# A change to a kernel

A Trainium2 kernel in raw Bass. Each change is traced through the code before it is run; then its result is given, and at the end why.

## The inputs

From the reference program:

~~~python
kernel_name = 'mk_decoder_preln_d2_seqx_r8_17c77f'
~~~

The reference program's inputs, by name, type and shape:

~~~text
x: float32 [32, 128, 128]
ctx_2048: float32 [32, 128, 256]
mask_BxS2_fk1: float32 [32, 128]
mask_BxS2_if0: int32 [32, 128]
L0_attn_w_qkv: float32 [8, 16, 48]
L0_attn_w_proj: float32 [8, 16, 16]
L0_attn_b_proj: float32 [128]
L0_xattn_W_src: float32 [256, 256]
L0_xattn_b_src: float32 [256]
L0_xattn_W_tgt: float32 [128, 128]
L0_xattn_b_tgt: float32 [128]
L0_xattn_W_out: float32 [128, 256]
L0_xattn_b_out: float32 [128]
L0_ffn_gate_W: float32 [128, 8]
L0_ffn_gate_b: float32 [8]
L0_ffn_W1: float32 [8, 128, 256]
L0_ffn_b1: float32 [8, 256]
L0_ffn_W2: float32 [8, 256, 128]
L0_ffn_b2: float32 [8, 128]
L0_ffn_ln_gamma: float32 [128]
L0_ffn_ln_beta: float32 [128]
L1_attn_W_in: float32 [548, 128]
L1_attn_conv_w: float32 [288, 4]
L1_attn_conv_b: float32 [288]
L1_attn_dt_bias: float32 [4]
L1_attn_A_log: float32 [4]
L1_attn_D: float32 [4]
L1_attn_norm_w: float32 [256]
L1_attn_W_out: float32 [128, 256]
L1_xattn_W_in: float32 [128, 128]
L1_xattn_b_in: float32 [128]
L1_xattn_g_res: float32 [128]
L1_xattn_g_init: float32 [256]
L1_ffn_U1: float32 [128, 32]
L1_ffn_V1: float32 [32, 512]
L1_ffn_b1: float32 [512]
L1_ffn_U2: float32 [512, 32]
L1_ffn_V2: float32 [32, 128]
L1_ffn_b2: float32 [128]
~~~

## The kernel

This version passes the check below. Parts that the changes do not touch are left out, as marked.

~~~python
from contextlib import ExitStack
import numpy as np
import concourse.bass as bass
from concourse import mybir
F32 = mybir.dt.float32
BF16 = mybir.dt.bfloat16
I32 = mybir.dt.int32
U32 = mybir.dt.uint32
ACT = mybir.ActivationFunctionType
ALU = mybir.AluOpType
AX = mybir.AxisListType
B, S, D, DC = 32, 128, 128, 256
G = 4
NG = B // G
GT = G * S
# ... lines 16 to 18 left out
E, HID = 8, 256
EC = HID // 128
DI, NS, HM, HP = 256, 16, 4, 64
TAPS = 4
# ... lines 23 to 36 stand in the diff
def places(cols):
    at, out = 0, {}
    for name, n in cols:
        out[name] = (at, at + n)
        at += n
    return out, at
# ... lines 43 to 52 stand in the diff
            return stack.enter_context(nc.sbuf_tensor(name, shape, dt))
        by_sem = []
        def sem(name, n=1):
            s = stack.enter_context(nc.semaphore(name))
            by_sem.append((s, n))
            return s
        def counter(g):
            def at(s, c):
                n = [k for t, k in by_sem if t is s][0]
                return g * n + c
            return at
        bank = [stack.enter_context(nc.psum_tensor(f"bank{i}", [128, 512], F32)) for i in range(8)]
        FB, BB = bank[0:4], bank[4:8]
        def seqs(b):
            return b[:, :].rearrange("p (b c) -> p b c", b=G)
        def cols(b):
            return slice(128 * b, 128 * b + 128)
# ... lines 70 to 76 stand in the diff
        tri = sb("tri", [128, 128])
        after = sb("after", [128, 128])
        tri_bf = sb("tri_bf", [128, 128], BF16)
        decay = sb("decay", [128, 128])
# ... lines 81 to 87 stand in the diff
        neg_a = sb("neg_a", [128, HM])
        gb = sb("gb", [128, 128])
        woutn = sb("woutn", [128, 2, 128])
        winn = sb("winn", [128, 128])
        def w(name, k=None, n=128):
            a, b = W_AT[name]
            return W[:, a:b] if k is None else W[:, a + k * n:a + (k + 1) * n]
        def wp(name, k=0):
            return WP[:, P_AT[name][0] + k:P_AT[name][0] + k + 1]
        def wr(name):
# ... lines 98 to 100 left out
        X = sb("X", [128, G, D])
# ... lines 102 to 115 left out
        PT = sb("PT", [128, 2, 4, 128])
        base = PT[:, 0, 0, :]
# ... lines 118 to 132 left out
        lsh = sb("lsh", [128, G, E])
        lex = sb("lex", [128, G, E])
# ... lines 135 to 140 stand in the diff
        OH = sb("OH", [128, G, 128], BF16)
        bnd = sb("bnd", [128, G, 128], BF16)
        csq = SM[:].rearrange("p a b c -> p (a b) c").rearrange("p (b k) c -> p b (k c)", k=2)
        css = sb("css", [128, G])
        cr = sb("cr", [128, G])
        XL = sb("XL", [128, G, D])
# ... lines 147 to 159 stand in the diff
        X3 = sb("X3", [128, G, D])
        xp = sb("xp", [128, 3, G, S + TAPS - 1])
        u = sb("u", [128, 3, G, S])
        th = sb("th", [128, 3, G, S])
        xs = sb("xs", [128, 2, G, S])
# ... lines 165 to 173 left out
        R = RE[:, 0:2, :].rearrange("p b (h t) -> p b h t", h=HM)
# ... lines 175 to 184 left out
        X4 = f1
        X4b = sb("X4b", [128, G, D])
        q6 = sb("q6", [128, G])
# ... lines 188 to 196 stand in the diff
        x_loaded, c_loaded, m_loaded, l_loaded, mt_loaded, stored = (
            sem(n, 16) for n in ("x_loaded", "c_loaded", "m_loaded", "l_loaded", "mt_loaded", "stored"))
        class Norms:
            def __init__(self, part, n):
# ... lines 201 to 208 left out
                self.xn_ready = sem(part + "_xn_ready", n)
                self.xt_psum = sem(part + "_xt_psum", 3)
                self.xt_ready = sem(part + "_xt_ready", 3)
        NF, NB = Norms("front", 3), Norms("back", 4)
# ... lines 213 to 222 left out
        neg_ready, bm_ready = sem("neg_ready"), sem("bm_ready")
        k1_psum, k1_ready, q1_psum, q1_ready = (sem(n, 2) for n in ("k1_psum", "k1_ready", "q1_psum", "q1_ready"))
# ... lines 225 to 241 stand in the diff
        conv_step, th_ready, bc_ready, xs_ready = sem("conv_step", 12), sem("th_ready", 3), sem("bc_ready", 2), sem("xs_ready", 2)
# ... lines 243 to 253 left out
        qf_psum, qf_ready, x6_psum, x6_ready = sem("qf_psum"), sem("qf_ready"), sem("x6_psum"), sem("x6_ready")
# ... lines 255 to 264 left out
        def run(engine, front, back):
# ... lines 266 to 268 left out
            alone(back(NG - 1), BACK_STAGES)
# ... lines 270 to 276 stand in the diff
                sp.dma_start(X[:], x_t[:, bass.ds(g * G, G), :]).then_inc(x_loaded, 16)
            def load_rest(g):
                sp.dma_start(C[:], c_t[:, bass.ds(g * G, G), :]).then_inc(c_loaded, 16)
                sp.dma_start(MT[:], m_t[:, bass.ds(g * G, G)]).then_inc(mt_loaded, 16)
                sp.dma_start(MB[:], mask[bass.ds(g * G, G), :].unsqueeze(0).broadcast_to([128, G, S])
                             ).then_inc(m_loaded, 16)
                sp.dma_start(LT[:], l_t[:, bass.ds(g * G, G)]).then_inc(l_loaded, 16)
            def load_next(g):
                at = counter(g)
                sp.wait_ge(NF.xn_ready, at(NF.xn_ready, 1))
# ... lines 287 to 303 left out
        def _(pool):
            pg = nc.gpsimd
            nconst = [0]
            def const(ins):
                nconst[0] += 1
                ins.then_inc(const_pool, 1)
                pool.wait_ge(const_pool, nconst[0])
# ... lines 311 to 314 left out
            for out_, step, sign, op in ((ident, 1, -1, ALU.is_equal), (tri, 1, -1, ALU.is_ge),
                                         (tri_bf, 1, -1, ALU.is_ge), (after, -1, 1, ALU.is_gt)):
                const(pg.affine_select(out=out_[:], in_=ones, pattern=[[step, 128]], compare_op=op,
                                       fill=0.0, base=0, channel_multiplier=sign))
            const(pg.iota(iota_row[:], pattern=[[1, 128]], base=0, channel_multiplier=0,
                          allow_small_or_imprecise_dtypes=True))
            const(pg.iota(iota_part1[:], pattern=[[0, 1]], base=1, channel_multiplier=1,
                          allow_small_or_imprecise_dtypes=True))
            const(pg.iota(base, pattern=[[1, 128]], base=0, channel_multiplier=-1,
                          allow_small_or_imprecise_dtypes=True))
            const(pg.tensor_scalar(base, base, 0.0, None, ALU.max))
            const(pg.memset(decay[:], float(-np.expm1(-PATCH_EPS))))
# ... lines 327 to 340 stand in the diff
                pool.wait_ge(N.ve_ready, at(N.ve_ready, k + 1))
                return pg.tensor_tensor(N.rstd[:], N.vs[:], halfneg[:, 0:G], ALU.pow)
            def front(g, first):
                at, prev = counter(g), counter(g - 1)
                pool.wait_ge(x_loaded, at(x_loaded, 16))
                pg.tensor_tensor(xb[:], X[:], over_g(wr("bproj")), ALU.add).then_inc(xb_ready, 1)
                inverse_std(at, NF, 0).then_inc(NF.rstd_ready, 1)
# ... lines 348 to 352 left out
                pg.tensor_tensor(cr[:], css[:], eps[:, 0:G], ALU.add).then_inc(cr_ready, 1)
                pool.wait_ge(cr_ready, at(cr_ready, 1))
                pg.tensor_tensor(cr[:], cr[:], halfneg[:, 0:G], ALU.pow).then_inc(cr_ready, 1)
# ... lines 356 to 358 left out
                pg.tensor_tensor(X1b[:], X1[:], over_g(wr("bout")), ALU.add).then_inc(xb_ready, 1)
                inverse_std(at, NF, 1).then_inc(NF.rstd_ready, 1)
# ... lines 361 to 363 left out
                if not first:
# ... lines 365 to 375 stand in the diff
                yield
                inverse_std(at, NB, 1).then_inc(NB.rstd_ready, 1)
                for _ in range(6):
                    yield
                pool.wait_ge(dA_ready, at(dA_ready, 1))
                for b in range(G):
                    if b >= 2:
                        pool.wait_ge(seg_psum, at(seg_psum, b - 1))
                    pg.tensor_tensor(R[:, b % 2, :, :], tri[:, :].unsqueeze(1).broadcast_to([128, HM, 128]),
                                     dA[:, b, :].unsqueeze(2).broadcast_to([128, HM, 128]),
                                     ALU.mult).then_inc(r_ready, 1)
# ... lines 387 to 406 left out
                pg.tensor_tensor(q6[:], NB.rstd[:], NB.rstd[:], ALU.mult).then_inc(r6_step, 1)
                pool.wait_ge(r6_step, at(r6_step, 2))
                pg.tensor_tensor(NB.vs[:], q6[:], NB.mv[:, :, 1], ALU.mult).then_inc(r6_step, 1)
                pool.wait_ge(r6_step, at(r6_step, 3))
                pg.tensor_tensor(q6[:], NB.vs[:], eps[:, 0:G], ALU.add).then_inc(r6_step, 1)
                pool.wait_ge(r6_step, at(r6_step, 4))
                pg.tensor_tensor(q6[:], q6[:], halfneg[:, 0:G], ALU.pow).then_inc(r6_step, 1)
                pool.wait_ge(r6_step, at(r6_step, 5))
                pg.tensor_tensor(NB.rstd[:], NB.rstd[:], q6[:], ALU.mult).then_inc(NB.rstd_ready, 1)
                for _ in range(4):
                    yield
# ... lines 418 to 430 stand in the diff
                def copy_xt(k, src, dst=XT):
                    act.wait_ge(NF.xt_psum, at(NF.xt_psum, k + 1))
                    ac.copy(dst[:], src[:, :]).then_inc(NF.xt_ready, 1)
                def exps(j0, n, scale):
                    for t in range(n + 3):
                        j = t - 2
                        if 0 <= j < n:
# ... lines 438 to 440 left out
                            ac.activation(PT[:, j % 2, :, :], FB[2][:, :], ACT.Exp, scale=scale).then_inc(pt_ready, 1)
# ... lines 442 to 461 left out
                ac.copy(AT[:], FB[2][:, :]).then_inc(at_ready, 1)
# ... lines 463 to 472 left out
                ac.copy(AT[:], FB[0][:, :]).then_inc(at_ready, 1)
                yield
# ... lines 475 to 482 stand in the diff
                ac.activation(lex[:], lsh[:], ACT.Exp).then_inc(lex_ready, 1)
# ... lines 484 to 489 left out
                if not first:
                    act.wait_ge(x5_psum, prev(x5_psum, 1))
                ac.copy(dp[:], seqs(FB[1])).then_inc(dp_ready, 1)
                yield
            def back(g):
                at = counter(g)
# ... lines 496 to 516 stand in the diff
                yield
# ... lines 518 to 521 left out
                ac.copy(xp[0:64, 2, :, TAPS - 1:], seqs(BB[2])[0:64]).then_inc(xp_ready, 1)
                yield
                for k in range(2):
                    act.wait_ge(xp_psum, at(xp_psum, k + 2))
                    ac.copy(xp[:, k, :, TAPS - 1:], seqs(BB[k])).then_inc(xp_ready, 1)
                act.wait_ge(dt_step, at(dt_step, 2))
                ac.activation(dte[:], dta[:], ACT.Exp).then_inc(dte_ready, 1)
# ... lines 529 to 572 left out
                for k in range(4):
                    act.wait_ge(hf_psum, at(hf_psum, k + 1))
                    ac.activation(HF[:, k, :], BB[k % 3][:, :], ACT.Gelu_apprx_tanh,
                                  bias=wp("bff1", k)).then_inc(hf_ready, 1)
# ... lines 577 to 580 left out
            run(act, front, back)
# ... lines 582 to 588 stand in the diff
            v.tensor_scalar(gb[:], wr("ginit"), float(np.exp(-PATCH_EPS)), None, ALU.mult).then_inc(const_vec, 1)
            dve.wait_ge(const_act, 1)
            v.tensor_scalar(neg_a[:], neg_a[:], -1.0, None, ALU.mult).then_inc(const_vec, 1)
            dve.wait_ge(const_vec, 5)
            dve.wait_ge(const_pool, N_CONST)
            carried = [0]
            def carry():
                k = carried[0] % 32
                carried[0] += 1
                v.memset(mark[:, k:k + 1], 0.0)
            def statistics(at, N, k, src):
                for b in range(G):
                    v.bn_stats(N.bst[:, b, :], src[:, b, :]).then_inc(N.bn_done, 1)
# ... lines 602 to 612 left out
            def front(g, first):
                at, prev = counter(g), counter(g - 1)
                links = [0]
                def link(ins):
                    links[0] += 1
                    ins.then_inc(link_sem, 1)
                    dve.wait_ge(link_sem, at(link_sem, links[0]))
# ... lines 620 to 630 left out
                def maxima(j0, n):
                    for t in range(n + 3):
                        if t < n:
# ... lines 634 to 637 left out
                            v.tensor_reduce(m, sc, AX.X, ALU.max).then_inc(max_ready, 1)
# ... lines 639 to 641 left out
                            v.tensor_tensor(SM[:, t % 2, :, :], sc, m.unsqueeze(2).broadcast_to([128, 4, 128]),
                                            ALU.subtract).then_inc(sm_ready, 1)
# ... lines 644 to 649 stand in the diff
                v.tensor_scalar(negrow[:], MB[:].rearrange("p b t -> p (b t)"), 0.0, -BIG, ALU.is_equal, ALU.mult
# ... lines 651 to 667 left out
                    v.scalar_tensor_tensor(KT[:, i, :], FB[i][:, :], wp("bk1", i),
                                           MB[:].rearrange("p b t -> p (b t)"), ALU.add, ALU.mult).then_inc(k1_ready, 1)
# ... lines 670 to 692 left out
                    v.scalar_tensor_tensor(QT[:, i, :], FB[i][:, :], wp("bq1", i),
                                           MB[:].rearrange("p b t -> p (b t)"), ALU.add, ALU.mult).then_inc(q1_ready, 1)
# ... lines 695 to 723 left out
                for r in range(2):
                    for b in range(G):
                        ins = v.tensor_scalar(oh[:, r, b, :], iota_row[:, 0:E], topf[:, b, r:r + 1], None, ALU.is_equal)
                ins.then_inc(oh_ready, 1)
# ... lines 728 to 740 stand in the diff
                link(v.tensor_tensor(lsh[:], lex[:], oh[:, 1, :, :], ALU.mult))
                link(v.tensor_reduce(l2[:], lsh[:], AX.X, ALU.add))
                link(v.tensor_tensor(gv[:, 1, :], l2[:], gv[:, 0, :], ALU.mult))
# ... lines 744 to 749 stand in the diff
                v.tensor_tensor(bi[:], bi[:], bw[:], ALU.add).then_inc(bi_step, 1)
# ... lines 751 to 764 left out
                if not first:
                    dve.wait_ge(x5_psum, prev(x5_psum, 1))
# ... lines 767 to 770 left out
                assert links[0] == LINKS, links
# ... lines 772 to 802 stand in the diff
                normed(at, NB, 0, f1, YN)
                dve.wait_ge(NB.xn_ready, at(NB.xn_ready, 1))
                v.tensor_tensor(f1[:], YN[:], over_g(wr("gamma")), ALU.mult).then_inc(gamma_done, 1)
                dve.wait_ge(gamma_done, at(gamma_done, 1))
                dve.wait_ge(xb_ready, at(xb_ready, 3))
                v.tensor_tensor(X3[:], f1[:], X2b[:], ALU.add).then_inc(x3_ready, 1)
# ... lines 809 to 815 left out
                def convolve(q, k):
# ... lines 817 to 819 left out
                    cw = P_AT["cw"][0] + TAPS * k
                    v.tensor_scalar(uk, xp[0:n, k, :, 0:S], WP[0:n, cw:cw + 1], wp("cb", k)[0:n], ALU.mult, ALU.add
                                    ).then_inc(conv_step, 1)
# ... lines 823 to 926 left out
                v.tensor_copy(Pt, BB[3][0:RANK, :]).then_inc(p_ready, 1)
# ... lines 928 to 931 left out
                v.tensor_copy(Qt, BB[3][0:RANK, :]).then_inc(qf_ready, 1)
# ... lines 933 to 936 left out
                v.tensor_tensor(X6[:], seqs(BB[3]), X5b[:], ALU.add).then_inc(x6_ready, 1)
                yield
            run(dve, front, back)
# ... lines 940 to 946 stand in the diff
                for b in range(G):
                    ins = nc.tensor.transpose(dst[:, cols(b)], src[:, b, :], ident[:])
                return ins
            def front(g, first):
                at, prev = counter(g), counter(g - 1)
                def attention(j0, n, width, values):
                    for t in range(n + 3):
                        if t < n:
                            i, q = t // 4, Q * (t % 4)
                            dst = FB[t % 2]
                            if t >= 2:
                                pe.wait_ge(sm_ready, at(sm_ready, j0 + t - 1))
                            if n == H1:
                                mm(dst[:, :], ones_bf[q:q + 1, :], negrow[q:q + 1, :], start=True, stop=False,
                                   skip_group_check=True)
# ... lines 962 to 1060 left out
                pe.wait_ge(NF.xn_ready, at(NF.xn_ready, 3))
                turn(FB[2], XL).then_inc(NF.xt_psum, 1)
                yield
                pe.wait_ge(NF.xt_ready, at(NF.xt_ready, 3))
                for b in range(G):
                    ins = mm(FB[0][:, E * b:E * b + E], XLT[:, cols(b)], w("gate"), start=True, stop=True)
# ... lines 1067 to 1076 stand in the diff
                yield
                pe.wait_ge(ohj_ready, at(ohj_ready, 1))
# ... lines 1079 to 1083 left out
                for b in range(G):
                    ins = mm(FB[2][:, cols(b)], bnd[:, b, :], tri_bf[:], start=True, stop=True)
# ... lines 1086 to 1134 stand in the diff
                yield
                pe.wait_ge(NB.xn_ready, at(NB.xn_ready, 2))
# ... lines 1137 to 1142 left out
                mm(BB[2][:, :], w("bc"), YNT[:], start=True, stop=True).then_inc(xp_psum, 1)
                yield
                for k in range(2):
                    mm(BB[k][:, :], w("xs", k), YNT[:], start=True, stop=True).then_inc(xp_psum, 1)
# ... lines 1147 to 1236 left out
def layout(i):
    f = np.float32
    Wt = np.zeros((128, W_N), f)
    Pc = np.zeros((128, P_N), f)
    def put(name, a, k=0):
        at = W_AT[name][0] + k
        Wt[:a.shape[0], at:at + a.shape[1]] = a
    def col(name, a, k=0):
        Pc[:a.shape[0], P_AT[name][0] + k] = a
# ... lines 1246 to 1251 left out
        at = 128 * (h // 4) + Q * (h % 4)
# ... lines 1253 to 1256 left out
    src, tgt = i["L0_xattn_W_src"].T, i["L0_xattn_W_tgt"].T
    for h in range(H1):
# ... lines 1259 to 1264 left out
        Pc[r:r + D1, P_AT["bq1"][0] + n] = i["L0_xattn_b_tgt"][mine]
    w_out = i["L0_xattn_W_out"].T
    for k in range(2):
# ... lines 1268 to 1278 stand in the diff
    put("bc", m_in[:, 2 * DI:2 * DI + NS], 0)
    put("bc", m_in[:, 2 * DI + NS:2 * DI + 2 * NS], 32)
    put("dt", m_in[:, 2 * DI + 2 * NS:])
    cw, cb = i["L1_attn_conv_w"], i["L1_attn_conv_b"]
    for k, (rows, at) in enumerate([(slice(0, 128), 0), (slice(128, 256), 0), (slice(256, 272), 0)]):
# ... lines 1284 to 1297 left out
    for k in range(4):
        put("u2", i["L1_ffn_U2"][128 * k:128 * k + 128], RANK * k)
        col("bff1", i["L1_ffn_b1"][128 * k:128 * k + 128], k)
    rows = [i["L0_attn_b_proj"], i["L0_xattn_b_src"][128:], i["L0_xattn_b_out"], i["L0_ffn_gate_b"],
# ... lines 1302 to 1314 stand in the diff
        a = np.ascontiguousarray(a)
# ... lines 1316 to 1321 left out
~~~

## The check

Each version is built for the chip and then run in the instruction-level simulator with its race detector on. The run must end, and the outputs must be finite and agree with the reference within bounds. A version can fail by a data race, a semaphore race, a deadlock, NaN or inf, wrong values, a read of memory that it has not written, or a refusal by the build. The simulator fills memory that was never written with NaN and refuses most reads of bytes that still belong to an earlier tile. The race detector takes semaphore waits and drains, with what follows from them, as order. Queue order serves between TensorE's matmuls and transposes, except in the row-tile case below; on another engine it does not order a compute instruction's write after an earlier compute instruction's read, whatever the distance. It also counts as data races, when nothing orders them, two engines on one PSUM bank and 32-partition quadrant, reads included; two matmuls from different row tiles of one tiling mode into one bank and quadrant; and two Pool instructions in which different Q7 cores both read or both write the same 16 partitions, the cores being counted from each operand's start partition. A wait on an engine's compute instruction covers its earlier compute instructions. Most reads of SBUF or PSUM bytes last written under another tensor's name are refused, padding included.

## Change 1, to the kernel above

~~~diff
--- before.py
+++ after.py
@@ -23,14 +23,20 @@
 FF, RANK = 512, 32
 LN_EPS = 1e-5
 PATCH_EPS = 1e-3
-N_CONST = 18
-FRONT_STAGES, BACK_STAGES = 57, 69
+N_CONST = 21
+FRONT_STAGES, BACK_STAGES = 57, 71
+SB = 128
+NBLK = GT // SB + E - 1
+RING = 4
+PIECES = [(0, 4), (4, 8), (8, NBLK)]
 BIG = 1e30
+T_W1, T_W2, T_B1, T_B2 = 0, HID, HID + EC * 128, HID + EC * 128 + EC
+T_N = T_B2 + 128
 W_COLS = [("q0", 4 * 128), ("k0", 4 * 128), ("v0", 128), ("proj", 128),
           ("k1", 2 * 2 * 128), ("v1", 2 * 128), ("q1", 2 * 128), ("out1", 2 * 128), ("gate", E),
-          ("w1", E * HID), ("w2", E * EC * 128), ("z", DI), ("xs", DI), ("bc", 128), ("dt", HM),
+          ("z", DI), ("xs", DI), ("bc", 128), ("dt", HM),
           ("mout", 2 * 128), ("win", 128), ("u1", RANK), ("u2", 4 * RANK)]
-P_COLS = [("bk1", 2), ("bq1", 2), ("b1", E * EC), ("cw", 3 * TAPS), ("cb", 3), ("bff1", 4),
+P_COLS = [("bk1", 2), ("bq1", 2), ("cw", 3 * TAPS), ("cb", 3), ("bff1", 4),
           ("normw", 2), ("gres", 1)]
 R_COLS = [("bproj", 128), ("bv1", 128), ("bout", 128), ("gateb", E), ("gamma", 128), ("beta", 128),
           ("dtb", HM), ("alog", HM), ("dskip", HM), ("bin", 128), ("ginit", 128), ("bff2", 128)]
@@ -43,10 +49,12 @@
 W_AT, W_N = places(W_COLS)
 P_AT, P_N = places(P_COLS)
 R_AT, R_N = places(R_COLS)
-def build(nc, x, ctx_in, mask, m_t, l_t, w_in, w_p, w_r, w_b2, w_v1, w_v2, out):
+def build(nc, x, ctx_in, mask, m_t, l_t, w_in, w_p, w_r, w_experts, w_v1, w_v2, out):
     x_t = x.rearrange("b t d -> t b d")
     c_t = ctx_in.rearrange("b t d -> t b d")
     o_t = out.rearrange("b t d -> t b d")
+    slots_x = nc.dram_tensor("slots_x", (NBLK * SB, D), F32).ap()
+    slots_y = nc.dram_tensor("slots_y", (NBLK * SB, D), F32).ap()
     stack = ExitStack()
     with stack:
         def sb(name, shape, dt=F32):
@@ -70,7 +78,6 @@
         W = sb("W", [128, W_N])
         WP = sb("WP", [128, P_N])
         WR = sb("WR", [128, R_N])
-        B2 = sb("B2", [E, 128])
         V1w = sb("V1w", [RANK, FF])
         V2w = sb("V2w", [RANK, 128])
         ident = sb("ident", [128, 128])
@@ -81,7 +88,10 @@
         ones_bf = sb("ones_bf", [128, 128], BF16)
         iota_row = sb("iota_row", [128, 128])
         iota_part1 = sb("iota_part1", [128, 1])
-        big_e = sb("big_e", [E, E, 128], BF16)
+        ones_f = sb("ones_f", [128, 128])
+        below = sb("below", [128, E, E])
+        filled = sb("filled", [128, GT // SB])
+        carry_at = sb("carry_at", [1, 32])
         halfneg = sb("halfneg", [128, 16])
         eps = sb("eps", [128, 16])
         mark = sb("mark", [1, 32])
@@ -135,6 +145,16 @@
         lsum = sb("lsum", [128, G])
         l2 = sb("l2", [128, G])
         oh = sb("oh", [128, 2, G, E])
+        ne = sb("ne", [128, 2, E])
+        full = sb("full", [128, 2, E, GT // SB])
+        nblk = sb("nblk", [128, 2, E])
+        endm = sb("endm", [128, 2, E, E])
+        endb = sb("endb", [128, 2, E])
+        start = sb("start", [128, 2, G, E])
+        at_e = sb("at_e", [128, 2, G, E])
+        slot = sb("slot", [128, 2, G])
+        le = sb("le", [128, 2, NBLK, E])
+        eb = sb("eb", [128, 2, NBLK])
         lf = sb("lf", [128, G])
         bi = sb("bi", [128, G])
         bw = sb("bw", [128, G])
@@ -147,13 +167,17 @@
         XLT = sb("XLT", [128, GT])
         X2b = sb("X2b", [128, G, D])
         gv = sb("gv", [128, 2, G])
-        ohT = sb("ohT", [E, 2, GT])
-        ohM = sb("ohM", [E, 2, GT], BF16)
+        pos = sb("pos", [128, 2, G], U32)
+        rows = sb("rows", [128, 2, NBLK], U32)
         sel = sb("sel", [128, G, 128])
         dp = sb("dp", [128, G, 128])
-        HS = sb("HS", [128, 3, GT])
-        boostT = sb("boostT", [128, GT])
-        eoT = sb("eoT", [128, GT])
+        wt = sb("wt", [128, RING, T_N])
+        xg = sb("xg", [128, NBLK, D])
+        xgT = sb("xgT", [128, NBLK, SB])
+        HS = sb("HS", [128, 3, EC, SB])
+        yo = sb("yo", [128, NBLK, D])
+        eo = sb("eo", [128, G, D])
+        boost = sb("boost", [128, G, D])
         f1 = sb("f1", [128, G, D])
         YN = sb("YN", [128, G, D])
         YNT = sb("YNT", [128, GT])
@@ -188,9 +212,10 @@
         X5 = X3
         X5b = X4b
         Pt = YNT[0:RANK, :]
-        Qt = boostT[0:RANK, :]
+        Qt = boost[0:RANK, :, :].rearrange("r b t -> r (b t)")
         X6 = sb("X6", [128, G, D])
         once = stack.enter_context(nc.semaphore("weights_loaded"))
+        slots_zeroed = stack.enter_context(nc.semaphore("slots_zeroed"))
         const_pool = stack.enter_context(nc.semaphore("pool_constants"))
         const_vec = stack.enter_context(nc.semaphore("vector_constants"))
         const_act = stack.enter_context(nc.semaphore("scalar_constants"))
@@ -225,17 +250,22 @@
         v1_psum, v1_part, v1_ready = sem("v1_psum"), sem("v1_part"), sem("v1_ready")
         gate_psum, lsh_ready, lex_ready, oh_ready = (
             sem(n) for n in ("gate_psum", "lsh_ready", "lex_ready", "oh_ready"))
-        oh_psum, ohm_ready = sem("oh_psum", 2), sem("ohm_ready", 2)
+        pos_ready, rows_ready = sem("pos_ready"), sem("rows_ready")
         lf_copied, bi_step, ohj_ready, cs_psum, nb_psum, bnd_ready, plug_psum, sel_ready = (
             sem(n, k) for n, k in (("lf_copied", 1), ("bi_step", 3), ("ohj_ready", 1), ("cs_psum", 1),
                                    ("nb_psum", 1), ("bnd_ready", 1), ("plug_psum", 1), ("sel_ready", 1)))
         css_ready, cr_ready, cu_ready, dp_psum, dp_ready = (
             sem(n, k) for n, k in (("css_ready", G), ("cr_ready", 2), ("cu_ready", 1), ("dp_psum", 1), ("dp_ready", 1)))
-        LINKS = 9
+        LINKS = 25
         link_sem = sem("gate_link", LINKS)
-        NH = 2 * E * EC
-        h_psum, h_act, h_vec, hs_used = sem("h_psum", NH), sem("h_act", NH // 2), sem("h_vec", NH // 2), sem("hs_used", NH)
-        eo_ready, boost_ready, et_psum, f_ready = sem("eo_ready", 2), sem("boost_ready"), sem("et_psum", 2), sem("f_ready", 2)
+        x_scattered, y_stored, eo_loaded = sem("x_scattered", 2 * G * 16), sem("y_stored", 2 * 3 * 16), sem("eo_loaded", 2 * G * 16)
+        xg_loaded = [sem(f"xg_loaded{k}", 2 * 16) for k in range(3)]
+        w_loaded = [sem(f"w_loaded{k}", 16 * len(range(k, 2 * NBLK, RING))) for k in range(RING)]
+        xg_psum, xg_ready = sem("xg_psum", 6), sem("xg_ready", 6)
+        NE, NO = 2 * ((NBLK + 1) // 2), 2 * (NBLK // 2)
+        h_psum, h_act, h_vec, y_psum, yo_ready = (
+            sem("h_psum", 2 * NBLK), sem("h_act", NE), sem("h_vec", NO), sem("y_psum", 2 * NBLK), sem("yo_ready", 2 * NBLK))
+        boost_ready, f_ready = sem("boost_ready"), sem("f_ready", 2)
         gamma_done, x3_ready = sem("gamma_done"), sem("x3_ready")
         z_psum, xp_psum, xp_ready, dt_psum = sem("z_psum", 2), sem("xp_psum", 3), sem("xp_ready", 3), sem("dt_psum")
         tz_ready, sz_ready = sem("tz_ready", 2), sem("sz_ready", 2)
@@ -270,7 +300,7 @@
         block = stack.enter_context(nc.Block())
         @block.sync
         def _(sp):
-            for dst, src in ((W, w_in), (WP, w_p), (WR, w_r), (B2, w_b2), (V1w, w_v1), (V2w, w_v2)):
+            for dst, src in ((W, w_in), (WP, w_p), (WR, w_r), (V1w, w_v1), (V2w, w_v2)):
                 sp.dma_start(dst[:], src).then_inc(once, 16)
             sp.sem_inc(stored, 1)
             def load_x(g):
@@ -327,14 +357,34 @@
             const(pg.tensor_tensor(base, decay[:], base, ALU.pow))
             const(pg.affine_select(out=decay[:], in_=base, pattern=[[1, 128]], compare_op=ALU.is_ge,
                                    fill=0.0, base=0, channel_multiplier=-1))
-            const(pg.memset(big_e[:], BIG))
-            const(pg.affine_select(out=big_e[:], in_=big_e[:], pattern=[[1, E], [0, 128]], compare_op=ALU.is_equal,
-                                   fill=0.0, base=0, channel_multiplier=-1))
+            const(pg.memset(ones_f[:], 1.0))
+            const(pg.memset(below[:], 1.0))
+            const(pg.affine_select(out=below[:], in_=below[:], pattern=[[1, E], [-1, E]], compare_op=ALU.is_ge,
+                                   fill=0.0, base=0, channel_multiplier=0))
+            const(pg.iota(filled[:], pattern=[[SB, GT // SB]], base=0, channel_multiplier=0,
+                          allow_small_or_imprecise_dtypes=True))
+            const(pg.memset(xg[:], 0.0))
+            pg.dma_start(slots_x.rearrange("(j p) d -> p j d", p=SB), xg[:]).then_inc(slots_zeroed, 16)
             pg.memset(V0[:], 1.0)
             pg.memset(V1[:], 1.0)
             const(pg.memset(xp[:], 0.0))
             assert nconst[0] == N_CONST
-            pool.wait_ge(once, 96)
+            pool.wait_ge(once, 80)
+            pool.wait_ge(slots_zeroed, 16)
+            carried = [0]
+            def carry():
+                k = carried[0] % 32
+                carried[0] += 1
+                pg.tensor_tensor(carry_at[:, k:k + 1], eps[0:1, 0:1], eps[0:1, 0:1], ALU.add)
+            def weights(at, m):
+                r, j = m // NBLK, m % NBLK
+                pg.indirect_dma_start(wt[:, m % RING, :], None, w_experts,
+                                      bass.IndirectOffsetOnAxis(ap=rows[:, r, j:j + 1], axis=0)
+                                      ).then_inc(w_loaded[m % RING], 16)
+            def scatter(r, src):
+                for b in range(G):
+                    pg.indirect_dma_start(slots_x, bass.IndirectOffsetOnAxis(ap=pos[:, r, b:b + 1], axis=0),
+                                          src[:, b, :], None).then_inc(x_scattered, 16)
             def inverse_std(at, N, k):
                 pool.wait_ge(N.mv_ready, at(N.mv_ready, G * (k + 1)))
                 pg.tensor_tensor(N.vs[:], N.mv[:, :, 1], eps[:, 0:G], ALU.add).then_inc(N.ve_ready, 1)
@@ -365,11 +415,56 @@
                     pool.wait_ge(x3_ready, prev(x3_ready, 1))
                 pg.tensor_tensor(X2b[:], X2[:], over_g(wr("beta")), ALU.add).then_inc(xb_ready, 1)
                 inverse_std(at, NF, 2).then_inc(NF.rstd_ready, 1)
-                for _ in range(FRONT_STAGES - 48):
+                for _ in range(6):
+                    yield
+                pool.wait_ge(NF.xn_ready, at(NF.xn_ready, 3))
+                carry()
+                pool.wait_ge(pos_ready, at(pos_ready, 1))
+                carry()
+                if not first:
+                    for k in range(3):
+                        pool.wait_ge(xg_loaded[k], prev(xg_loaded[k], 32))
+                        carry()
+                    pool.wait_ge(yo_ready, prev(yo_ready, 2 * NBLK))
+                    carry()
+                scatter(0, XL)
+                pool.wait_ge(rows_ready, at(rows_ready, 1))
+                carry()
+                for m in range(RING):
+                    weights(at, m)
+                for _ in range(FRONT_STAGES - 54):
                     yield
             def back(g):
                 at = counter(g)
-                for _ in range(39):
+                for r in range(2):
+                    for _ in range(6):
+                        yield
+                    for j in range(NBLK):
+                        m = r * NBLK + j + RING
+                        if m < 2 * NBLK:
+                            pool.wait_ge(yo_ready, at(yo_ready, m - RING + 1))
+                            carry()
+                            weights(at, m)
+                        if j < NBLK - 1:
+                            yield
+                    pool.wait_ge(y_stored, at(y_stored, 48 * (r + 1)))
+                    carry()
+                    if r == 1:
+                        pool.wait_ge(f_ready, at(f_ready, 1))
+                        carry()
+                    for b in range(G):
+                        pg.indirect_dma_start(eo[:, b, :], None, slots_y,
+                                              bass.IndirectOffsetOnAxis(ap=pos[:, r, b:b + 1], axis=0)
+                                              ).then_inc(eo_loaded, 16)
+                    yield
+                    yield
+                    if r == 0:
+                        pool.wait_ge(boost_ready, at(boost_ready, 1))
+                        carry()
+                        scatter(1, boost)
+                        yield
+                        yield
+                        yield
                     yield
                 inverse_std(at, NB, 0).then_inc(NB.rstd_ready, 1)
                 yield
@@ -418,13 +513,13 @@
                 pool.wait_ge(x5_ready, at(x5_ready, 1))
                 pg.tensor_tensor(X5b[:], X5[:], over_g(wr("bff2")), ALU.add).then_inc(xbb_ready, 1)
                 inverse_std(at, NB, 3).then_inc(NB.rstd_ready, 1)
-                for _ in range(BACK_STAGES - 61):
+                for _ in range(BACK_STAGES - 63):
                     yield
             run(pool, front, back)
         @block.scalar
         def _(act):
             ac = nc.scalar
-            act.wait_ge(once, 96)
+            act.wait_ge(once, 80)
             ac.activation(neg_a[:], wr("alog"), ACT.Exp).then_inc(const_act, 1)
             def front(g, first):
                 at, prev = counter(g), counter(g - 1)
@@ -475,8 +570,6 @@
                 yield
                 yield
                 yield
-                if not first:
-                    act.wait_ge(boost_ready, prev(boost_ready, 1))
                 copy_xt(2, FB[2], XLT)
                 yield
                 act.wait_ge(lsh_ready, at(lsh_ready, 1))
@@ -496,21 +589,47 @@
                 def copy_xt(k, src):
                     act.wait_ge(NB.xt_psum, at(NB.xt_psum, k + 1))
                     ac.copy(YNT[:], src[:, :]).then_inc(NB.xt_ready, 1)
+                def load_slots(r):
+                    act.wait_ge(x_scattered, at(x_scattered, G * 16 * (r + 1)))
+                    for k, (a, b) in enumerate(PIECES):
+                        act.dma_start(xg[:, a:b, :], slots_x[SB * a:SB * b, :].rearrange("(j p) d -> p j d", p=SB)
+                                      ).then_inc(xg_loaded[k], 16)
+                def store_slots(k):
+                    a, b = PIECES[k]
+                    act.wait_ge(yo_ready, at(yo_ready, r * NBLK + b))
+                    act.dma_start(slots_y[SB * a:SB * b, :].rearrange("(j p) d -> p j d", p=SB), yo[:, a:b, :]
+                                  ).then_inc(y_stored, 16)
+                load_slots(0)
                 for r in range(2):
-                    for n in range(E * EC + 2):
-                        m = r * E * EC + n
-                        if n < E * EC and n % 2 == 0:
+                    for k, (a, b) in enumerate(PIECES):
+                        act.wait_ge(xg_psum, at(xg_psum, 3 * r + k + 1))
+                        ac.copy(xgT[:, a:b, :].rearrange("d j s -> d (j s)"), BB[k][:, 0:SB * (b - a)]
+                                ).then_inc(xg_ready, 1)
+                        yield
+                    for t in range(NBLK + 2):
+                        m = r * NBLK + t
+                        if t < NBLK and t % 2 == 0:
                             act.wait_ge(h_psum, at(h_psum, m + 1))
                             if m >= 3:
-                                act.wait_ge(hs_used, at(hs_used, m - 2))
-                            ac.activation(HS[:, m % 3, :], BB[m % 2][:, :], ACT.Relu,
-                                          bias=wp("b1", n)).then_inc(h_act, 1)
-                        yield
-                    act.wait_ge(hs_used, at(hs_used, (r + 1) * E * EC))
-                    if r == 1:
-                        act.wait_ge(et_psum, at(et_psum, 1))
-                    ac.copy(eoT[:], BB[2][:, :]).then_inc(eo_ready, 1)
-                    yield
+                                act.wait_ge(y_psum, at(y_psum, m - 2))
+                            for c in range(EC):
+                                b1 = T_B1 + c
+                                ins = ac.activation(HS[:, m % 3, c, :], BB[t % 2][:, SB * c:SB * c + SB], ACT.Relu,
+                                                    bias=wt[:, m % RING, b1:b1 + 1])
+                            ins.then_inc(h_act, 1)
+                        for k, (a, b) in enumerate(PIECES[:2]):
+                            if t == b + 2:
+                                store_slots(k)
+                        yield
+                    store_slots(2)
+                    yield
+                    yield
+                    if r == 0:
+                        yield
+                        yield
+                        load_slots(1)
+                        yield
+                        yield
                 yield
                 yield
                 yield
@@ -582,7 +701,7 @@
         @block.vector
         def _(dve):
             v = nc.vector
-            dve.wait_ge(once, 96)
+            dve.wait_ge(once, 80)
             for k in range(2):
                 v.tensor_scalar(woutn[:, k, :], w("mout", k), wp("normw", k), None, ALU.mult).then_inc(const_vec, 1)
             v.tensor_scalar(winn[:], w("win"), wp("gres"), None, ALU.mult).then_inc(const_vec, 1)
@@ -644,6 +763,33 @@
                         if t == n // 2 + 2:
                             attended(0 if n == H0 else 2, 0, n // 2, D // n, j0 + n // 2)
                         yield
+                def slots(upto, total):
+                    dims = [128, 2, E, E]
+                    link(v.tensor_reduce(ne[:], total.rearrange("p r b e -> p r e b"), AX.X, ALU.add))
+                    link(v.tensor_tensor(full[:], ne[:].unsqueeze(3).broadcast_to([128, 2, E, GT // SB]),
+                                         filled[:].unsqueeze(1).unsqueeze(1).broadcast_to([128, 2, E, GT // SB]),
+                                         ALU.is_gt))
+                    link(v.tensor_reduce(nblk[:], full[:], AX.X, ALU.add))
+                    link(v.tensor_tensor(endm[:], nblk[:].unsqueeze(2).broadcast_to(dims),
+                                         below[:].unsqueeze(1).broadcast_to(dims), ALU.mult))
+                    link(v.tensor_reduce(endb[:], endm[:], AX.X, ALU.add))
+                    dims = [128, 2, NBLK, E]
+                    link(v.tensor_tensor(le[:], endb[:].unsqueeze(2).broadcast_to(dims),
+                                         iota_row[:, 0:NBLK].unsqueeze(1).unsqueeze(3).broadcast_to(dims), ALU.is_le))
+                    link(v.tensor_reduce(eb[:], le[:], AX.X, ALU.add))
+                    link(v.tensor_scalar(eb[:], eb[:], float(E - 1), 128.0, ALU.min, ALU.mult))
+                    if not first:
+                        dve.wait_ge(eo_loaded, prev(eo_loaded, 2 * G * 16))
+                    v.tensor_scalar(rows[:], eb[:], iota_part1[:, 0:1], 1.0, ALU.add, ALU.subtract
+                                    ).then_inc(rows_ready, 1)
+                    link(v.tensor_tensor(nblk[:], endb[:], nblk[:], ALU.subtract))
+                    link(v.tensor_scalar(start[:, :, 0, :], nblk[:], float(SB), -1.0, ALU.mult, ALU.add))
+                    for b in range(1, G):
+                        link(v.tensor_tensor(start[:, :, b, :], total[:, :, b - 1, :], start[:, :, b - 1, :], ALU.add))
+                    link(v.tensor_tensor(at_e[:], upto, start[:], ALU.add))
+                    link(v.tensor_tensor(at_e[:], at_e[:], oh[:], ALU.mult))
+                    link(v.tensor_reduce(slot[:], at_e[:], AX.X, ALU.add))
+                    v.tensor_copy(pos[:], slot[:]).then_inc(pos_ready, 1)
                 dve.wait_ge(x_loaded, at(x_loaded, 16))
                 statistics(at, NF, 0, X)
                 dve.wait_ge(m_loaded, at(m_loaded, 16))
@@ -728,13 +874,6 @@
                 dve.wait_ge(l_loaded, at(l_loaded, 16))
                 v.tensor_copy(lf[:], LT[:]).then_inc(lf_copied, 1)
                 yield
-                if not first:
-                    dve.wait_ge(hs_used, prev(hs_used, NH))
-                for r in range(2):
-                    dve.wait_ge(oh_psum, at(oh_psum, r + 1))
-                    ps = FB[[1, 3][r]][0:E, :]
-                    v.tensor_copy(ohT[:, r, :], ps)
-                    v.tensor_scalar(ohM[:, r, :], ps, 1.0, None, ALU.subtract).then_inc(ohm_ready, 1)
                 dve.wait_ge(lex_ready, at(lex_ready, 1))
                 link(v.tensor_reduce(lsum[:], lex[:], AX.X, ALU.add))
                 link(v.reciprocal(gv[:, 0, :], lsum[:]))
@@ -744,6 +883,8 @@
                 yield
                 dve.wait_ge(cs_psum, at(cs_psum, 1))
                 v.tensor_scalar(bi[:], FB[0][:, 0:G], 1.0, None, ALU.subtract).then_inc(bi_step, 1)
+                slots(FB[0][:, 64:128].rearrange("p (r b e) -> p r b e", r=2, b=G),
+                      FB[0][:, 128:192].rearrange("p (r b e) -> p r b e", r=2, b=G))
                 dve.wait_ge(bi_step, at(bi_step, 1))
                 v.tensor_scalar(bw[:], bi[:], 0.0, float(S), ALU.is_lt, ALU.mult).then_inc(bi_step, 1)
                 dve.wait_ge(bi_step, at(bi_step, 2))
@@ -772,31 +913,46 @@
             def back(g):
                 at = counter(g)
                 def weighted(r):
-                    dve.wait_ge(et_psum, at(et_psum, r + 1))
                     for b in range(G):
-                        ins = v.scalar_tensor_tensor(f1[:, b, :], BB[3][:, cols(b)], gv[:, r, b:b + 1],
+                        ins = v.scalar_tensor_tensor(f1[:, b, :], eo[:, b, :], gv[:, r, b:b + 1],
                                                      (XL if r == 0 else f1)[:, b, :], ALU.mult, ALU.add)
                     ins.then_inc(f_ready, 1)
                 for r in range(2):
-                    for n in range(E * EC + 2):
-                        m = r * E * EC + n
-                        if n < E * EC and n % 2:
+                    yield
+                    yield
+                    yield
+                    for t in range(NBLK + 2):
+                        m = r * NBLK + t
+                        if t < NBLK and t % 2:
                             dve.wait_ge(h_psum, at(h_psum, m + 1))
                             if m >= 3:
-                                dve.wait_ge(hs_used, at(hs_used, m - 2))
-                            v.tensor_scalar(HS[:, m % 3, :], BB[m % 2][:, :], wp("b1", n), 0.0, ALU.add, ALU.max
-                                            ).then_inc(h_vec, 1)
-                        if r == 1 and n == 3:
-                            weighted(0)
-                        yield
+                                dve.wait_ge(y_psum, at(y_psum, m - 2))
+                            for c in range(EC):
+                                b1 = T_B1 + c
+                                ins = v.tensor_scalar(HS[:, m % 3, c, :], BB[t % 2][:, SB * c:SB * c + SB],
+                                                      wt[:, m % RING, b1:b1 + 1], 0.0, ALU.add, ALU.max)
+                            ins.then_inc(h_vec, 1)
+                        if t >= 2:
+                            m -= 2
+                            dve.wait_ge(y_psum, at(y_psum, m + 1))
+                            if r == 1 and t == 2:
+                                dve.wait_ge(y_stored, at(y_stored, 48))
+                            v.tensor_tensor(yo[:, t - 2, :], BB[2 + t % 2][:, 0:D], wt[:, m % RING, T_B2:T_B2 + D],
+                                            ALU.add).then_inc(yo_ready, 1)
+                        yield
+                    yield
+                    yield
+                    dve.wait_ge(eo_loaded, at(eo_loaded, G * 16 * (r + 1)))
                     if r == 0:
-                        dve.wait_ge(hs_used, at(hs_used, E * EC))
-                        dve.wait_ge(eo_ready, at(eo_ready, 1))
-                        v.scalar_tensor_tensor(boostT[:], BB[2][:, :], 0.5, XLT[:], ALU.mult, ALU.add
-                                               ).then_inc(boost_ready, 1)
-                    yield
-                weighted(1)
-                yield
+                        v.scalar_tensor_tensor(boost[:], eo[:], 0.5, XL[:], ALU.mult, ALU.add).then_inc(boost_ready, 1)
+                        weighted(0)
+                        yield
+                        yield
+                        yield
+                        yield
+                    else:
+                        weighted(1)
+                        yield
                 dve.wait_ge(f_ready, at(f_ready, 2))
                 statistics(at, NB, 0, f1)
                 yield
@@ -940,7 +1096,7 @@
         @block.tensor
         def _(pe):
             mm = nc.tensor.matmul
-            pe.wait_ge(once, 96)
+            pe.wait_ge(once, 80)
             pe.wait_ge(const_vec, 5)
             pe.wait_ge(const_pool, N_CONST)
             def turn(dst, src):
@@ -1067,10 +1223,8 @@
                 ins.then_inc(gate_psum, 1)
                 yield
                 pe.wait_ge(oh_ready, at(oh_ready, 1))
-                for r in range(2):
-                    for b in range(G):
-                        ins = nc.tensor.transpose(FB[[1, 3][r]][0:E, cols(b)], oh[:, r, b, :], ident[:])
-                    ins.then_inc(oh_psum, 1)
+                mm(FB[0][:, 64:128], tri[:], oh[:].rearrange("t r b e -> t (r b e)"), start=True, stop=True)
+                mm(FB[0][:, 128:192], ones_f[:], oh[:].rearrange("t r b e -> t (r b e)"), start=True, stop=True)
                 pe.wait_ge(lf_copied, at(lf_copied, 1))
                 mm(FB[0][:, 0:G], tri[:], lf[:], start=True, stop=True).then_inc(cs_psum, 1)
                 yield
@@ -1086,49 +1240,50 @@
                 ins.then_inc(plug_psum, 1)
                 yield
                 pe.wait_ge(cu_ready, at(cu_ready, 1))
-                pe.wait_ge(ohm_ready, at(ohm_ready, 2))
                 mm(FB[1][:, :], decay[:], cu[:].rearrange("q b c -> q (b c)"), start=True, stop=True
                    ).then_inc(dp_psum, 1)
                 yield
             def back(g):
                 at = counter(g)
                 def relu_done(m):
-                    s = h_vec if m % 2 else h_act
-                    pe.wait_ge(s, at(s, m // 2 + 1))
-                pe.wait_ge(ohm_ready, at(ohm_ready, 2))
+                    r, j = m // NBLK, m % NBLK
+                    if j % 2:
+                        pe.wait_ge(h_vec, at(h_vec, r * NO // 2 + j // 2 + 1))
+                    else:
+                        pe.wait_ge(h_act, at(h_act, r * NE // 2 + j // 2 + 1))
                 for r in range(2):
-                    src = XLT if r == 0 else boostT
-                    acc = BB[2]
-                    for t in range(E * EC + 2):
-                        m = r * E * EC + t
-                        if t == 0:
-                            if r == 1:
-                                pe.wait_ge(boost_ready, at(boost_ready, 1))
-                            mm(acc[:, :], B2[:], ohT[:, r, :], start=True, stop=False, skip_group_check=True)
-                        if t < E * EC:
-                            if m >= 2:
+                    for k, (a, b) in enumerate(PIECES):
+                        pe.wait_ge(xg_loaded[k], at(xg_loaded[k], 16 * (r + 1)))
+                        for j in range(a, b):
+                            ins = nc.tensor.transpose(BB[k][:, cols(j - a)], xg[:, j, :], ident[:])
+                        ins.then_inc(xg_psum, 1)
+                        yield
+                    pe.wait_ge(xg_ready, at(xg_ready, 3 * r + 3))
+                    for t in range(NBLK + 2):
+                        m = r * NBLK + t
+                        if t < NBLK:
+                            pe.wait_ge(w_loaded[m % RING], at(w_loaded[m % RING], 16 * (m // RING + 1)))
+                            if t >= 2:
                                 relu_done(m - 2)
-                            mm(BB[m % 2][:, :], w("w1", t), src[:], start=True, stop=False, skip_group_check=True)
-                            mm(BB[m % 2][:, :], big_e[:, t // EC, :], ohM[:, r, :], start=False, stop=True,
-                               skip_group_check=True).then_inc(h_psum, 1)
+                            for c in range(EC):
+                                ins = mm(BB[t % 2][:, SB * c:SB * c + SB],
+                                         wt[:, m % RING, T_W1 + 128 * c:T_W1 + 128 * c + 128], xgT[:, t, :],
+                                         start=True, stop=True)
+                            ins.then_inc(h_psum, 1)
                         if t >= 2:
-                            n = t - 2
-                            relu_done(m - 2)
-                            mm(acc[:, :], w("w2", n), HS[:, (m - 2) % 3, :], start=False, stop=n == E * EC - 1,
-                               skip_group_check=True).then_inc(hs_used, 1)
-                        if r == 1 and t == 2:
-                            pe.wait_ge(eo_ready, at(eo_ready, 1))
-                            for b in range(G):
-                                ins = nc.tensor.transpose(BB[3][:, cols(b)], eoT[:, cols(b)], ident[:])
-                            ins.then_inc(et_psum, 1)
-                        yield
-                    yield
-                pe.wait_ge(eo_ready, at(eo_ready, 2))
-                pe.wait_ge(f_ready, at(f_ready, 1))
-                for b in range(G):
-                    ins = nc.tensor.transpose(BB[3][:, cols(b)], eoT[:, cols(b)], ident[:])
-                ins.then_inc(et_psum, 1)
-                yield
+                            m -= 2
+                            if t >= NBLK:
+                                relu_done(m)
+                            if t >= 4:
+                                pe.wait_ge(yo_ready, at(yo_ready, m - 1))
+                            for c in range(EC):
+                                ins = mm(BB[2 + t % 2][:, 0:D], HS[:, m % 3, c, :],
+                                         wt[:, m % RING, T_W2 + 128 * c:T_W2 + 128 * c + 128],
+                                         start=c == 0, stop=c == EC - 1)
+                            ins.then_inc(y_psum, 1)
+                        yield
+                    for _ in range(6 if r == 0 else 3):
+                        yield
                 yield
                 yield
                 yield
@@ -1268,11 +1423,11 @@
         put("v1", src[128 * k:128 * k + 128, 128:], 128 * k)
         put("out1", w_out[128 * k:128 * k + 128], 128 * k)
     put("gate", i["L0_ffn_gate_W"])
-    for e in range(E):
-        put("w1", i["L0_ffn_W1"][e], HID * e)
-        for c in range(EC):
-            put("w2", i["L0_ffn_W2"][e, 128 * c:128 * c + 128], 128 * (EC * e + c))
-            col("b1", i["L0_ffn_b1"][e, 128 * c:128 * c + 128], EC * e + c)
+    table = np.concatenate([
+        i["L0_ffn_W1"],
+        i["L0_ffn_W2"].reshape(E, EC, 128, 128).transpose(0, 2, 1, 3).reshape(E, 128, EC * 128),
+        i["L0_ffn_b1"].reshape(E, EC, 128).transpose(0, 2, 1),
+        np.broadcast_to(i["L0_ffn_b2"][:, None, :], (E, 128, 128))], axis=2).reshape(E * 128, T_N)
     m_in = i["L1_attn_W_in"].T
     put("z", m_in[:, 0:DI])
     put("xs", m_in[:, DI:2 * DI])
@@ -1302,13 +1457,13 @@
             i["L0_ffn_ln_gamma"], i["L0_ffn_ln_beta"], i["L1_attn_dt_bias"], i["L1_attn_A_log"], i["L1_attn_D"],
             i["L1_xattn_b_in"], i["L1_xattn_g_init"][:128], i["L1_ffn_b2"]]
     Rr = np.ascontiguousarray(np.broadcast_to(np.concatenate(rows), (128, R_N)))
-    return Wt, Pc, Rr, i["L0_ffn_b2"], i["L1_ffn_V1"], i["L1_ffn_V2"]
+    return Wt, Pc, Rr, table, i["L1_ffn_V1"], i["L1_ffn_V2"]
 def kernel(**inputs):
     import concourse.bacc as bacc
     from concourse.bass_utils import run_bass_kernel_spmd
     i = {k: np.asarray(a) for k, a in inputs.items()}
     arrays = [i["x"], i["ctx_2048"], i["mask_BxS2_fk1"], i["mask_BxS2_fk1"].T, i["mask_BxS2_if0"].T, *layout(i)]
-    names = ["x", "ctx", "mask", "mask_t", "lens_t", "w", "wp", "wr", "b2", "v1", "v2"]
+    names = ["x", "ctx", "mask", "mask_t", "lens_t", "w", "wp", "wr", "experts", "v1", "v2"]
     nc = bacc.Bacc("TRN2", target_bir_lowering=False, num_devices=1)
     feed, args = {}, []
     for name, a in zip(names, arrays):
~~~

### Trace

1. Hunks in order.
 - Constants: N_CONST 21, BACK_STAGES 71, NBLK = 4+7 = 11, RING 4, T_N = 256+256+2+128 = 642.
 - Buffers: W and WP shrink, and B2 is removed. DRAM `slots_x`, `slots_y` are added, with SBUF `wt`, `xg`, `xgT`, `yo`, `eo`, `boost`, `pos`, `rows` and small routing tiles. `Qt` moves onto `boost`.
 - Semaphores: `x_scattered`, `y_stored`, `eo_loaded`, `xg_loaded[3]`, `w_loaded[4]`, `xg_psum`, `y_psum`, `yo_ready`; LINKS 25; `once` 80.
 - Pool: constants, zero DMA, `carry`, gathers, scatters.
 - ACT: slot loads and stores, `xgT` copies, even relus.
 - DVE: `slots`, odd relus, `yo`, `boost`, `weighted`.
 - PE: count matmuls in FB[0], transposes in BB[0..2], h in BB[0/1], y in BB[2/3].
 - Host: the expert table.

2. Counts. Five loads of 16 give 80, and all four engines wait for 80. Pool constants lose 2 and gain 5 (ones_f, two for below, filled, xg): 18-2+5 = 21. `slots` links: ne, full, nblk, endm, endb, le, eb, eb, nblk, start, three in the loop, at_e, at_e, slot = 16; 9+16 = 25. All agree.

3. Space. Added: wt 10272, xg, xgT and yo 16896, HS 3072, eo and boost 4096, and roughly 3 KiB small. Removed: W 16384, old HS 6144, ohT 4096, ohM and big_e 4096, boostT and eoT 4096, B2 512. Growth is about 2 KiB.

4. Routing arithmetic. `tri[p,m]` is 1 for m>=p, so columns 64:128 hold inclusive counts; `ones_f` gives totals on all partitions. `full` compares ne with 0,128,256,384, so nblk is the ceiling. `below` keeps i-j>=0, so endb is the inclusive end. `le` counts ended experts, which is block j's expert. start = 128*(end-n)-1 plus earlier groups' totals; adding the inclusive count gives a zero-based slot. The worst case is 512 tokens in 4+7 = 11 blocks, inside 1408 rows. `rows` = 128*expert + (p+1) - 1, at most 1023, in a table of 1024 rows. Unused blocks are clamped to expert 7.

5. Operand legality. Each DVE instruction in `slots` takes at most one PSUM tensor (total or upto). Access patterns have partition plus three dims. Pool touches only SBUF and DRAM, so the PSUM ban stated in the Trainium skill, "PSUM — Partial Sum Buffer", is kept.

6. FB[0]: do three `start=True` matmuls spoil one another? That page says the flag clears bits, not data, and nothing later accumulates; columns 64:128, 128:192 and 0:4 survive. DVE reads follow `cs_psum`. The next PE stage waits `ohj_ready`; its producer is left out. If it is the one-hot of `bi`, it depends on `bi_step` 3, which DVE issues after `slots`.

7. Removed waits. `ohm_ready`, `oh_psum`: FB[1] and FB[3] lose both that write and that read. `hs_used` guarded ohT/ohM, now gone. ACT's `boost_ready` guarded XLT, now read only by the PE gate matmuls, and `xt_psum` of a later turn covers these. `eo_ready`, `et_psum` leave with eoT.

8. Expert loop, r=0. PE waits each `xg_loaded[k]` 16 and transposes 4, 4, 3 blocks into BB[0], BB[1], BB[2] (at most 512 columns). `xg_ready` 3 precedes h in BB[0]. At t=2 it waits relu of block 0, then rewrites BB[0]; y of block 0 goes to BB[2]. At t=3 `h_vec` 1 comes first, so DVE's older BB[3] read of X6 is covered. At t=4, m=2 waits `yo_ready` 1, block 0, the former user of BB[2]. At t=12, m=10: relu_done(10) = h_act 6, yo_ready 9. For r=1, offsets are 6 and 5, matching NE=12, NO=10.

9. HS: block m uses m%3 and waits `y_psum` m-2, meaning block m-3 finished. For m=3 that is 1. At a new group's m=0..2, `xg_psum` and `h_psum` put ACT and DVE after PE's last y matmul. Closed.

10. wt ring: Pool loads m into slot m%4 after yo_ready m-3, block m-4. DVE's yo there follows y_psum, which follows both relus' bias reads through relu_done. w_loaded has 6,6,5,5 loads; the wait is 16*(m//4+1), last 96 for m=20. Only one load per semaphore is in flight, so the shared-semaphore hazard of the Trainium skill, "DMA: Bandwidth & Descriptors", does not arise.

11. `slots_x`: the zero DMA reads xg after its const wait, and Pool waits slots_zeroed 16. Scatter 0 follows xn_ready 3 and pos_ready. ACT waits all 64 before loading. Scatter 1 follows boost_ready, behind DVE's y_psum, behind PE's three xg_loaded, so old reads ended. The next group's scatter waits xg_loaded 32 for each k. Could four scatters in flight overlap? Slots are unique by step 4, within and between groups b, so the bytes written are disjoint. Whether the detector follows actual rows cannot be seen here.

12. `slots_y`: stores wait yo_ready 4, 8, 11; Pool waits y_stored 48, then gathers. For r=1, DVE's eo_loaded 64 precedes its yo, so stores follow the old gathers. Rewriting yo in r=1 waits y_stored 48; in the next group, eo_loaded 128 implies y_stored 96.

13. eo and f1: gather 1 waits f_ready 1, after the boost and weighted(0) reads. weighted(1) reads f1 written by DVE: f_ready, then Pool, then eo_loaded 128 gives a true order. XL, read by scatter DMA, is rewritten only after DVE's eo_loaded chain, which includes ACT's x_scattered wait.

14. pos and rows rewrites: DVE waits prev eo_loaded 128. This implies both scatters, all gathers and, through yo_ready 22, all weight loads. eb is read by the rows instruction without a link, but the following nblk link covers it.

15. boost and Qt: Qt is a view of the same tensor, so no name changes. Scatter 1 read boost before eo_loaded 128, and Qt is written later. The next boost follows PE's work.

16. Stages: does a queue wait on a later stage? r=0 takes Pool 6+10+2+3+1 = 22, ACT 3+13+2+4 = 22, DVE 3+13+2+4 = 22, PE 3+13+6 = 22. r=1 ends at 41 on Pool, DVE and PE. ACT is at 40 where the former version was at 38, so the shift is 2 everywhere. Pool at stage 16 waits y_stored, which ACT issues at 16; DVE waits eo at 18; Pool waits boost at 18; ACT loads at 20; PE transposes at 22. Front waits on the previous eo_loaded come late, against back stage 38. `run` is partly left out, but no backward wait appears.

17. Pool `carry` writes partition 0 only, core 0 throughout, and reads eps there. In the loop a column is reused after a whole group's 29 calls, with waits returning to Pool. Unused slots hold zeros or earlier finite rows, so no NaN arises. Host table: W2 is reordered to [hid, chunk, d], b1 to [hid, chunk], b2 broadcast; offsets 0, 256, 512, 514 fit the reads.

18. Weighing: no fault was found. The riskiest access is the indirect scatter into `slots_x` beside ACT's reloads, closed by `pool.wait_ge(boost_ready, ...)` and by the prev `xg_loaded` waits. What remains is how the detector views four parallel scatters, and the unprinted front lines. The forecast is that the version should pass.

Verdict before the run: it passes the check (chance of passing: 75 in 100).

### Result

The version passed the check.

## Why change 1 passed

A near version failed with a data race:

~~~text
PsumBankConflict: PSUM bank conflict (core 0): PE WRITE(bank7) and the earlier DVE READ(bank7) both use PSUM bank 7, partitions 0-31, and nothing orders them: the earlier instruction is DVE instruction #2600 and engine PE is only synchronized with DVE instructions through #2598.
Prior Instruction I-2645 : DVE TensorTensor wait:S[stored]>=R[DVE_tmp_2642] out=[dt.float32@X6_set:[[512, 128], [1, 512]]] in=[dt.float32@bank7_set:[[512, 128], [1, 512]], dt.float32@X4b_set:[[512, 128], [1, 512]]] op=AluOpType.add  update:S[x6_ready]++1
[cut]
~~~

From that version to this one:

~~~diff
--- before.py
+++ after.py
@@ -938,5 +938,5 @@
                             if r == 1 and t == 2:
                                 dve.wait_ge(y_stored, at(y_stored, 48))
-                            v.tensor_tensor(yo[:, t - 2, :], BB[3 - t % 2][:, 0:D], wt[:, m % RING, T_B2:T_B2 + D],
+                            v.tensor_tensor(yo[:, t - 2, :], BB[2 + t % 2][:, 0:D], wt[:, m % RING, T_B2:T_B2 + D],
                                             ALU.add).then_inc(yo_ready, 1)
                         yield
@@ -1278,5 +1278,5 @@
                                 pe.wait_ge(yo_ready, at(yo_ready, m - 1))
                             for c in range(EC):
-                                ins = mm(BB[3 - t % 2][:, 0:D], HS[:, m % 3, c, :],
+                                ins = mm(BB[2 + t % 2][:, 0:D], HS[:, m % 3, c, :],
                                          wt[:, m % RING, T_W2 + 128 * c:T_W2 + 128 * c + 128],
                                          start=c == 0, stop=c == EC - 1)
~~~

The tightest place is the first y matmul of the last group. The second expert block's product goes to `BB[3]` (bank7), which DVE last read in the previous group's `v.tensor_tensor(X6[:], seqs(BB[3]), X5b[:], ALU.add)`.

With `BB[2 + t % 2]`, t=2 writes `BB[2]`. Its last reader there, ACT's third `xgT` copy, is covered by `pe.wait_ge(xg_ready, at(xg_ready, 3 * r + 3))`. Bank7 is first written at t=3, after `relu_done(m - 2)` has waited for `h_vec` 1. DVE issues that increment after its X6 add, and the checker's stated rule is that a wait on an engine's compute instruction covers its earlier compute instructions.

The near version wrote `BB[3 - t % 2]`, so bank7 came at t=2. There `relu_done` waits on `h_act` 1, an ACT increment. By the message, everything PE had waited for ordered it behind DVE only through #2598. The message names the X6 add, #2600, as the unordered read. The PE instruction is cut away, but the first PE write of bank7 after that add, by the printed code, is the next group's t=2 y matmul, and the diff moves only the y matmuls and their reads.

The deciding rule, two engines on one bank and quadrant, is in the message and in the Trainium skill's "PSUM — Partial Sum Buffer", which reports `PSUM_COLLISION` for a TensorE write against a VectorE read. The near version on a chip: not run.

The trace in hindsight. The forecast was right. Step 8 decided it: it put `h_vec` 1 before the t=3 write and named the old X6 read of `BB[3]`, the very pair in the near version's message. Step 18 ranked the `slots_x` scatter as riskier; the near run shows the bank order was at least as tight.

Recounted: 25 links, 21 constants, 22 stages for the first round, 41 or 40 after the second, 29 carries.

Steps 6, 13, 15 and 16 rested partly on left-out lines (`ohj_ready`'s producer, the XL write, Qt's readers, `run`). The pass settles for the checker the open doubt in step 11 about four scatters in flight; it settles nothing about the chip.

To carry over. When a loop alternates PSUM banks and relu engines by parity, check for each bank's first write after a phase change that the wait before it comes from the engine that last read that bank, on that read or a later compute instruction, or from a chain that includes that read.
